# A change to a kernel

A Trainium2 kernel in Tile. Each change is traced through the code before it is run; then its result is given, and at the end why.

## The inputs

The reference program's inputs, by name, type and shape:

~~~text
x: float32 [8, 256, 32, 32]
L0_conv_g1: float32 [256]
L0_conv_b1: float32 [256]
L0_conv_wq: float32 [256, 256]
L0_conv_bq: float32 [256]
L0_conv_wk: float32 [256, 256]
L0_conv_bk: float32 [256]
L0_conv_wv: float32 [1024, 256]
L0_conv_bv: float32 [1024]
L0_conv_wp: float32 [256, 1024]
L0_conv_bp: float32 [256]
L0_conv_g2: float32 [256]
L0_conv_b2: float32 [256]
L0_conv_w1: float32 [1024, 256]
L0_conv_bb1: float32 [1024]
L0_conv_w2: float32 [256, 1024]
L0_conv_bb2: float32 [256]
L1_conv_w1: float32 [64, 256]
L1_conv_bn1_g: float32 [64]
L1_conv_bn1_b: float32 [64]
L1_conv_bn1_m: float32 [64]
L1_conv_bn1_v: float32 [64]
L1_conv_woff: float32 [27, 64, 3, 3]
L1_conv_boff: float32 [27]
L1_conv_w2: float32 [64, 64, 3, 3]
L1_conv_dcn_b: float32 [64]
L1_conv_bn2_g: float32 [64]
L1_conv_bn2_b: float32 [64]
L1_conv_bn2_m: float32 [64]
L1_conv_bn2_v: float32 [64]
L1_conv_w3: float32 [256, 64]
L1_conv_bn3_g: float32 [256]
L1_conv_bn3_b: float32 [256]
L1_conv_bn3_m: float32 [256]
L1_conv_bn3_v: float32 [256]
L2_conv_weights: float32 [256, 256, 3, 3]
L2_conv_gamma: float32 [256]
L2_conv_beta: float32 [256]
L3_conv_w_cv1: float32 [128, 256, 3, 3]
L3_conv_bn1_g: float32 [128]
L3_conv_bn1_b: float32 [128]
L3_conv_bn1_m: float32 [128]
L3_conv_bn1_v: float32 [128]
L3_conv_w_dw: float32 [128, 1, 3, 3]
L3_conv_b_dw: float32 [128]
L3_conv_ln_g: float32 [128]
L3_conv_ln_b: float32 [128]
L3_conv_w_inp: float32 [128, 128]
L3_conv_b_inp: float32 [128]
L3_conv_w_off: float32 [128, 72]
L3_conv_b_off: float32 [72]
L3_conv_w_msk: float32 [128, 36]
L3_conv_b_msk: float32 [36]
L3_conv_w_out: float32 [128, 256]
L3_conv_b_out: float32 [256]
L3_conv_bn2_g: float32 [256]
L3_conv_bn2_b: float32 [256]
L3_conv_bn2_m: float32 [256]
L3_conv_bn2_v: float32 [256]
~~~

## The kernel

This version passes the check below. Parts that the changes do not touch are left out, as marked.

~~~python
from contextlib import ExitStack
import concourse.bass as bass
import concourse.tile as tile
from concourse import mybir
from concourse.masks import make_identity
from concourse._compat import with_exitstack
F32 = mybir.dt.float32
BF16 = mybir.dt.bfloat16
I32 = mybir.dt.int32
I16 = mybir.dt.int16
AF = mybir.ActivationFunctionType
ALU = mybir.AluOpType
AX = mybir.AxisListType
PSUM = bass.MemoryType.PSUM
DRAM = bass.MemoryType.DRAM
P = 128
C = 256
H = W = 32
N = H * W
HALF = N // 2
NT = N // P
# ... lines 22 to 25 left out
PF = 1152
# ... lines 27 to 29 left out
CB = 64
K2 = 9
G3, GC = 4, 32
GK = G3 * K2
VW = W + 2
VF = (H + 4) * VW + 4
SB = 10
SR = SB * 3 * G3
QP = N // 4
# ... lines 39 to 48 left out
BN_L1A, BN_L1B, BN_L1C, BN_L3A, BN_L3B = 0, 1, 2, 4, 5
def interior(flat, rows=H, row0=0):
    o = (row0 + 1) * PW
    return flat[:, o : o + rows * PW].rearrange("c (r w) -> c r w", w=PW)[:, :, 1 : W + 1]
def tap(flat, t, rows, row0):
    o = (row0 + t // 3) * PW + t % 3
    return flat[:, o : o + rows * PW].rearrange("c (r w) -> c r w", w=PW)[:, :, 0:W]
def window(flat, sx, sy, rows=H, row0=0):
    o = (row0 + sy) * VW + sx
    return flat[:, o : o + rows * VW].rearrange("c (r w) -> c r w", w=VW)[:, :, 0:W]
def pixels(ap):
    return ap.rearrange("c (r w) -> c r w", w=W)
@with_exitstack
def conv_seq_kernel(ctx: ExitStack, tc: tile.TileContext, d: dict, out: bass.AP):
    nc = tc.nc
    x_in = d["x"]
    B = x_in.shape[0]
    const = ctx.enter_context(tc.tile_pool(name="const", bufs=1))
    dram = ctx.enter_context(tc.tile_pool(name="dram", bufs=1, space=DRAM))
# ... lines 68 to 70 left out
    ident = const.tile([P, P], F32, name="ident")
# ... lines 72 to 76 left out
    def col(name, i=0, n=1, p=P):
        o = COL[name] + i
        return vec[:p, o : o + n]
    bn_s = const.tile([P, 7], F32, name="bn_s")
# ... lines 81 to 89 left out
    shift_out = const.tile([P, 2], F32, name="shift_out")
# ... lines 91 to 104 left out
        nc.scalar.activation(s, var, AF.Sqrt, bias=eps)
# ... lines 106 to 112 left out
    with ExitStack() as s0:
# ... lines 114 to 166 left out
        def project_qk(b, g, i):
# ... lines 168 to 170 left out
            wt, scale, bias = ((wq, 4.0, bq4), (wk, 1.0, bk1))[which]
            cols = slice(h * HALF, (h + 1) * HALF)
# ... lines 173 to 201 left out
        def enter_max(m):
            b, g, h = m
            q, _ = qks[b, g]
# ... lines 205 to 219 left out
        avs, sums = {}, {}
# ... lines 221 to 247 left out
        def invert(m, i):
            cols = slice(i * P, (i + 1) * P)
            nc.vector.reciprocal(rows[m][:, cols], rows[m][:, cols])
        def scale(m, pair):
# ... lines 252 to 258 left out
        def add_projected(b, g, t, h):
# ... lines 260 to 265 left out
            xs = x[:, t, b, h * HALF : (h + 1) * HALF]
# ... lines 267 to 280 left out
        for n, m in enumerate(blocks):
            b, g, h = m
            t0 = n * NT
            i = groups.index((b, g)) + 1
            nxt = groups[i] if i < len(groups) else None
# ... lines 286 to 318 left out
        with tc.manual_schedule(engines={mybir.EngineType.PE, mybir.EngineType.Activation, mybir.EngineType.DVE, mybir.EngineType.Pool}):
# ... lines 320 to 328 left out
    acc_d = dram.tile([B, P, 2, N], I16, name="acc_d")
    scaling = const.tile([P, 2], F32, name="scaling")
    with ExitStack() as s1_:
# ... lines 332 to 359 left out
        ws = w.tile([P, 2, 9, C], BF16, name="ws")
        xbs = [w.tile([P, 2, PF], BF16, name=f"xb{i}") for i in range(2)]
        for t in xbs:
            nc.gpsimd.memset(t, 0.0)
        sb = s1_.enter_context(tc.tile_pool(name="b_sb", bufs=2))
        hp = s1_.enter_context(tc.tile_pool(name="b_h", bufs=12))
        one = s1_.enter_context(tc.tile_pool(name="b_one", bufs=1))
        gp = s1_.enter_context(tc.tile_pool(name="b_g", bufs=3))
        pm = s1_.enter_context(tc.tile_pool(name="b_pm", bufs=2, space=PSUM))
        po = s1_.enter_context(tc.tile_pool(name="b_po", bufs=1, space=PSUM))
        pl = s1_.enter_context(tc.tile_pool(name="b_pl", bufs=3, space=PSUM))
        px = s1_.enter_context(tc.tile_pool(name="b_px", bufs=1, space=PSUM))
        pc = s1_.enter_context(tc.tile_pool(name="b_pc", bufs=1, space=PSUM))
        def bank():
            return pl.tile([P, 512], F32, name="pl")
        def fold_norm():
            s2, t2 = batch_norm(1, col("g2", 0, 2), col("b2", 0, 2))
# ... lines 377 to 383 left out
            nc.vector.tensor_add(bb1, ps[:, 0:8], col("bb1", 0, 8))
# ... lines 385 to 387 left out
        def signs(t):
            wf = gp.tile([P, 9, C], F32, name="g")
            nc.sync.dma_start(wf, d["l2_w"][t * P : (t + 1) * P])
            nc.scalar.activation(ws[:, t], wf, AF.Sign)
            nc.scalar.activation(wf, wf, AF.Abs)
            size = w.tile([P, C], F32, name=f"size{t}")
            nc.vector.tensor_reduce(size, wf.rearrange("p k o -> p o k"), AX.X, ALU.add)
# ... lines 395 to 402 left out
        def hidden(b, h, ht):
# ... lines 404 to 407 left out
            nc.scalar.activation(hh, ps, AF.Relu, bias=bb1[:, ht : ht + 1])
            nc.vector.tensor_scalar_min(hh, hh, 6.0)
            hids[b, h, ht] = hh
        def mlp_out(b, h, t):
# ... lines 412 to 414 left out
            xs = x[:, t, b, h * HALF : (h + 1) * HALF]
            nc.vector.scalar_tensor_tensor(xs, ps, col("bb2", t), xs, ALU.add, ALU.add)
        def corners(pool, wpool, pos, mask, npts, order):
            shape = [P, NT, npts, 2]
            nc.vector.tensor_scalar(pos, pos, -1.0, float(H), ALU.max, ALU.min)
# ... lines 420 to 426 left out
            nc.vector.tensor_scalar_min(low, low, float(H - 1))
# ... lines 428 to 430 left out
            nc.vector.tensor_scalar(lo, hi, -1.0, 1.0, ALU.mult, ALU.add)
            iy, ix = order
            cell = pool.tile([P, NT, npts], F32, name="cell")
            nc.vector.scalar_tensor_tensor(cell, low[:, :, :, iy], float(PW), low[:, :, :, ix], ALU.mult, ALU.add)
            wts = wpool.tile([P, NT, npts, 4], F32, name="wts")
            wm = pool.tile([P, NT, npts], F32, name="wm")
            for dy, wy in ((0, lo), (1, hi)):
                nc.vector.tensor_mul(wm, wy[:, :, :, iy], mask)
# ... lines 439 to 448 left out
        def reduced(b):
# ... lines 450 to 453 left out
            for h in range(2):
                r = slice(h * CB, (h + 1) * CB)
                nc.scalar.activation(
                    interior(h1, H // 2, h * H // 2), pixels(ps[r, :]), AF.Relu, bias=twice[r, 1:2], scale=twice[r, 0:1],
                )
        def table(b):
            v = one.tile([P, NCH, CB], F32, name="v1")
            for c0, c1_ in ((0, 8), (8, NCH)):
                ps = bank()
                for ch in range(c0, c1_):
                    nc.tensor.transpose(ps[:, (ch - c0) * CB : (ch - c0 + 1) * CB], h1[:, ch * P : (ch + 1) * P], ident[:CB, :CB])
                nc.scalar.copy(v[:, c0:c1_, :].rearrange("p a c -> p (a c)"), ps[:, : (c1_ - c0) * CB])
# ... lines 466 to 468 left out
        def offsets(b):
            offc = one.tile([CB, HALF], F32, name="offc")
            ps = bank()
            for k in range(9):
                for h in range(2):
                    nc.tensor.matmul(
                        ps[32 * h : 32 * h + 32, :], woff[:, k, :], tap(h1, k, H // 2, h * H // 2), start=k == 0, stop=k == 8,
                    )
            nc.scalar.activation(offc, ps[:CB, :], AF.Identity, bias=boff)
            offs[b] = offc
        def places(b):
            offc = offs.pop(b)
            ps = bank()
            for t in range(4):
                nc.tensor.transpose(ps[:, t * CB : (t + 1) * CB], offc[:, t * P : (t + 1) * P], ident[:CB, :CB])
            mask = one.tile([P, NT, K2], F32, name="mask")
            pos = one.tile([P, NT, K2, 2], F32, name="pos")
            for h in range(2):
                off = ps[:, : 4 * CB].rearrange("p (t o) -> p t o", o=CB)[:, :, 32 * h : 32 * h + 27]
                ts = slice(4 * h, 4 * h + 4)
                nc.scalar.activation(mask[:, ts, :], off[:, :, 18:27], AF.Sigmoid)
                nc.vector.tensor_add(pos[:, ts], off[:, :, 0:18].rearrange("p t (k i) -> p t k i", i=2), grid[:, ts])
            cell, wtss[b] = corners(one, sb, pos, mask, K2, (0, 1))
            idxs[b] = sb.tile([P, NT, K2], I32, name="idx")
            nc.vector.tensor_scalar_add(idxs[b], cell, float(PW + 1))
        def gather(b, t):
            g = gp.tile([P, K2, 4 * CB], F32, name="g")
            for k in range(K2):
# ... lines 497 to 502 left out
        def sample(b, t):
            g = gs.pop((b, t))
            gv = g.rearrange("p k (q c) -> p (k q) c", c=CB)
            wt = wtss[b][:, t].rearrange("p k q -> p (k q)").unsqueeze(2).to_broadcast([P, K2 * 4, CB])
            nc.vector.tensor_mul(gv, gv, wt)
            nc.vector.tensor_add(g[:, :, 0 : 2 * CB], g[:, :, 0 : 2 * CB], g[:, :, 2 * CB :])
            s = sb.tile([P, K2, CB], F32, name="samp")
            nc.vector.tensor_add(s, g[:, :, 0:CB], g[:, :, CB : 2 * CB])
            samps[b, t] = s
        def turn(b, t):
            sf = samps.pop((b, t)).rearrange("p k c -> p (k c)")
            if t == 0:
                sts[b] = one.tile([P, 5, N], F32, name="st")
            st = sts[b]
            ps = bank()
            for i in range(4):
                nc.tensor.transpose(ps[:, i * P : (i + 1) * P], sf[:, i * P : (i + 1) * P], ident)
            if t % 4 == 0:
                xcs[b] = px.tile([P, HALF], F32, name="px")
            nc.tensor.transpose(xcs[b][:CB, (t % 4) * P : (t % 4 + 1) * P], sf[:, 512:576], ident)
            nc.scalar.copy(st[:, 0:4, t * P : (t + 1) * P], ps.rearrange("p (i n) -> p i n", n=P))
            if t % 4 == 3:
                nc.scalar.copy(st[:CB, 4, (t // 4) * HALF : (t // 4 + 1) * HALF], xcs.pop(b)[:CB, :])
        h2s = {}
        def contract(b):
            st = sts.pop(b)
# ... lines 529 to 535 left out
            h2s[b] = one.tile([P, HALF], F32, name="h2")
            nc.scalar.activation(h2s[b], ps, AF.Relu, bias=twice[:, 3:4], scale=twice[:, 2:3])
        def expand(b, t):
            h2 = h2s[b]
            pss = [bank() for _ in range(2)]
            for h in range(2):
                r = slice(h * CB, (h + 1) * CB)
                nc.tensor.matmul(pss[h], c3[r, t * P : (t + 1) * P], h2[r, :], start=True, stop=True)
            i = BN_L1C + t
            for h in range(2):
                xs = x[:, t, b, h * HALF : (h + 1) * HALF]
                nc.vector.scalar_tensor_tensor(xs, pss[h], bn_s[:, i : i + 1], xs, ALU.mult, ALU.add)
            xs = x[:, t, b, :]
            nc.scalar.activation(xs, xs, AF.Relu, bias=bn_t[:, i : i + 1])
        def sign(b):
            for t in range(2):
                nc.scalar.activation(interior(xbs[b % 2][:, t, :]), pixels(x[:, t, b, :]), AF.Sign)
        def convolve(b, o, h):
            ps = pc.tile([P, HALF], F32, name="pc")
            n = 0
            for t in range(2):
                for k in range(9):
                    nc.tensor.matmul(
                        ps, ws[:, t, k, o * P : (o + 1) * P], tap(xbs[b % 2][:, t, :], k, H // 2, h * H // 2),
                        start=n == 0, stop=n == 17,
                    )
                    n += 1
            nc.vector.bn_stats(stats[:, 2, o, 2 * b + h, :], ps)
            ac = sb.tile([P, HALF], I16, name="ac", bufs=3)
            nc.scalar.copy(ac, ps)
            nc.sync.dma_start(acc_d[b, :, o, h * HALF : (h + 1) * HALF], ac)
        PERIOD = 85.0
        pieces = []
        def at(time, f, *args):
            pieces.append((time, len(pieces), lambda: f(*args)))
        for b in range(B):
            t0 = b * PERIOD
            for i in range(8):
                at(t0 + 3.5 * i, hidden, b, 0, i)
                at(t0 + 28 + 3.5 * i, hidden, b, 1, i)
            for t in range(2):
                at(t0 + 34 + 7 * t, mlp_out, b, 0, t)
                at(t0 + 60 + 4 * t, mlp_out, b, 1, t)
            at(t0 + 69, reduced, b)
            at(t0 + 72, offsets, b)
            at(t0 + 74, table, b)
            at(t0 + 77, places, b)
            for t in range(NT):
                at(t0 + 80 + 0.01 * t, gather, b, t)
                at(t0 + 98 + 9.9 * t, sample, b, t)
                at(t0 + 104 + 9.9 * t, turn, b, t)
            at(t0 + 178, contract, b)
            for t in range(2):
                at(t0 + 182 + 4 * t, expand, b, t)
            tc0 = ((3.6, 5.6, 6.6)[b] if b < 3 else 8) * PERIOD + (4 + 18 * (b - 3) if b > 2 else 0)
            if b == B - 1:
                tc0 = t0 + 190
            at(tc0 - 2, sign, b)
            for i, (o, h) in enumerate(((0, 0), (0, 1), (1, 0), (1, 1))):
                at(tc0 + (10 if b < 3 else 4.5) * i, convolve, b, o, h)
        with tc.manual_schedule(engines={mybir.EngineType.PE, mybir.EngineType.Activation, mybir.EngineType.DVE, mybir.EngineType.Pool}):
            bb1 = fold_norm()
            sizes = [signs(t) for t in range(2)]
            at(50.0, scale_signs, sizes)
            for _, _, f in sorted(pieces, key=lambda p: p[:2]):
                f()
        s3, t3 = batch_norm(2, col("gamma", 0, 2), col("beta", 0, 2), pre=scaling)
    with ExitStack() as s3_:
        w = s3_.enter_context(tc.tile_pool(name="d_w", bufs=1))
        wc = w.tile([P, 2, 9, P], F32, name="wc")
        nc.sync.dma_start(wc, d["l3_wcv1"].rearrange("(t p) k o -> p t k o", p=P))
        winp = w.tile([P, P], F32, name="winp")
        nc.sync.dma_start(winp, d["l3_winp"])
        wout = w.tile([P, C], F32, name="wout")
        nc.sync.dma_start(wout, d["l3_wout"])
        binp = w.tile([P, 1], F32, name="binp")
        nc.sync.dma_start(binp, d["l3_binp"].unsqueeze(1))
        wom0 = w.tile([P, 3 * GK], F32, name="wom0")
        nc.sync.dma_start(wom0, d["l3_wom"])
        bom0 = w.tile([P, 3 * GK], F32, name="bom0")
        nc.sync.dma_start(bom0, d["l3_bom"].partition_broadcast(P))
        wom = w.tile([P, 3 * GK], F32, name="wom")
        bom = w.tile([P, 3 * GK], F32, name="bom")
        for src, dst in ((wom0, wom), (bom0, bom)):
            for i in range(2):
                nc.vector.tensor_copy(
                    dst[:, i * GK : (i + 1) * GK].rearrange("p (k g) -> p g k", g=G3),
                    src[:, i : 2 * GK : 2].rearrange("p (g k) -> p g k", k=K2),
                )
            nc.vector.tensor_copy(
                dst[:, 2 * GK :].rearrange("p (k g) -> p g k", g=G3), src[:, 2 * GK :].rearrange("p (g k) -> p g k", k=K2),
            )
        center = w.tile([P, P], F32, name="center")
# ... lines 629 to 649 stand in the diff
            return pp.tile([P, 512], F32, name="ps")
        group = w.tile([P, G3], F32, name="group")
# ... lines 652 to 810 stand in the diff
        nc.tensor.transpose(ps[:1, :P], most, ident)
        far = const.tile([1, 1], F32, name="far")
        nc.vector.tensor_reduce(far, ps[:1, :P], AX.X, ALU.max)
        nc.vector.tensor_scalar(far, far, 1.0, None, ALU.is_gt)
        flag = const.tile([1, 1], I32, name="flag")
        nc.vector.tensor_copy(flag, far)
    with tc.If(nc.values_load(flag[0:1, 0:1]) > 0):
        with ExitStack() as s3_:
            w = s3_.enter_context(tc.tile_pool(name="d_w", bufs=1))
            wc = w.tile([P, 2, 9, P], F32, name="wc")
            nc.sync.dma_start(wc, d["l3_wcv1"].rearrange("(t p) k o -> p t k o", p=P))
            winp = w.tile([P, P], F32, name="winp")
            nc.sync.dma_start(winp, d["l3_winp"])
            wom = w.tile([P, 3 * GK], F32, name="wom")
            nc.sync.dma_start(wom, d["l3_wom"])
            wout = w.tile([P, C], F32, name="wout")
            nc.sync.dma_start(wout, d["l3_wout"])
            binp = w.tile([1, P], F32, name="binp")
            nc.sync.dma_start(binp, d["l3_binp"].unsqueeze(0))
            inside = w.tile([1, PF], F32, name="inside")
            nc.sync.dma_start(inside, d["inside"].unsqueeze(0))
            bom = w.tile([P, 3 * GK], F32, name="bom")
            nc.sync.dma_start(bom, d["l3_bom"].partition_broadcast(P))
            grid = w.tile([P, NT, GK, 2], F32, name="grid3")
            nc.sync.dma_start(grid, d["grid3"])
            first = w.tile([P, GK], F32, name="first")
            nc.sync.dma_start(first, d["first"].partition_broadcast(P))
            mean_w = w.tile([P, P], F32, name="mean_w")
            nc.vector.memset(mean_w, 1.0 / P)
            xpad = w.tile([P, 2, PF], F32, name="xpad")
            nc.gpsimd.memset(xpad, 0.0)
            h3s = [w.tile([P, PF], F32, name=f"h3_{i}") for i in range(2)]
            for t in h3s:
                nc.gpsimd.memset(t, 0.0)
            sb = s3_.enter_context(tc.tile_pool(name="d_sb", bufs=2))
            one = s3_.enter_context(tc.tile_pool(name="d_one", bufs=1))
            gp = s3_.enter_context(tc.tile_pool(name="d_g", bufs=6))
            pp = s3_.enter_context(tc.tile_pool(name="d_ps", bufs=8, space=PSUM))
            def bank3():
                return pp.tile([P, 512], F32, name="ps")
            def l3_front(b):
                for t in range(2):
                    nc.scalar.copy(interior(xpad[:, t, :]), pixels(x[:, t, b, :]))
                h3 = h3s[b % 2]
                for h in range(2):
                    ps = bank3()
                    n = 0
                    for t in range(2):
                        for k in range(9):
                            nc.tensor.matmul(
                                ps, wc[:, t, k, :], tap(xpad[:, t, :], k, H // 2, h * H // 2), start=n == 0, stop=n == 17,
                            )
                            n += 1
                    nc.scalar.activation(
                        interior(h3, H // 2, h * H // 2), pixels(ps), AF.Silu,
                        bias=bn_t[:, BN_L3A : BN_L3A + 1], scale=bn_s[:, BN_L3A : BN_L3A + 1],
                    )
                v = sb.tile([P, NCH, P], F32, name="v3")
                for c0 in range(0, NCH, 4):
                    c1_ = min(c0 + 4, NCH)
                    ps = bank3()
                    for ch in range(c0, c1_):
                        dst = ps[:, (ch - c0) * P : (ch - c0 + 1) * P]
                        nc.tensor.matmul(dst, h3[:, ch * P : (ch + 1) * P], winp, start=True, stop=False)
                        nc.tensor.matmul(dst, inside[:, ch * P : (ch + 1) * P], binp, start=False, stop=True)
                    nc.vector.tensor_copy(v[:, c0:c1_, :].rearrange("p a c -> p (a c)"), ps[:, : (c1_ - c0) * P])
                table = dram.tile([G3 * TR, 4 * GC], F32, name=f"table3_{b}")
                for g in range(G3):
                    for i, (dy, dx) in enumerate(CORNERS):
                        write_table(table[g * TR : (g + 1) * TR, i * GC : (i + 1) * GC], v[:, :, g * GC : (g + 1) * GC], dy * PW + dx)
                dw = one.tile([P, N], F32, name="dw")
                dwv = pixels(dw)
                nc.vector.tensor_scalar(dwv, tap(h3, 0, H, 0), col("w_dw", 0), col("b_dw"), ALU.mult, ALU.add)
                for k in range(1, 9):
                    nc.vector.scalar_tensor_tensor(dwv, tap(h3, k, H, 0), col("w_dw", k), dwv, ALU.mult, ALU.add)
                ge = one.tile([P, N], F32, name="ge")
                for h in range(2):
                    cols = slice(h * HALF, (h + 1) * HALF)
                    ps = bank3()
                    nc.tensor.matmul(ps, mean_w, dw[:, cols], start=True, stop=True)
                    nc.vector.tensor_sub(dw[:, cols], dw[:, cols], ps)
                    sq = sb.tile([P, HALF], F32, name="sq")
                    nc.scalar.activation(sq, dw[:, cols], AF.Square)
                    ps = bank3()
                    nc.tensor.matmul(ps, mean_w, sq, start=True, stop=True)
                    nc.scalar.activation(sq, ps, AF.Sqrt, bias=eps)
                    nc.vector.reciprocal(sq, sq)
                    nc.vector.tensor_mul(dw[:, cols], dw[:, cols], sq)
                nc.scalar.activation(ge, dw, AF.Gelu, bias=col("ln_b"), scale=col("ln_g"))
                om = one.tile([P, NT, 3 * GK], F32, name="om")
                for h in range(2):
                    ps = bank3()
                    for t in range(4):
                        nc.tensor.matmul(
                            ps[:, t * 108 : (t + 1) * 108], ge[:, (4 * h + t) * P : (4 * h + t + 1) * P], wom, start=True, stop=True,
                        )
                    nc.vector.tensor_add(
                        om[:, 4 * h : 4 * h + 4, :], ps[:, :432].rearrange("p (t o) -> p t o", o=108),
                        bom.unsqueeze(1).to_broadcast([P, 4, 108]),
                    )
                mask = one.tile([P, NT, GK], F32, name="mask")
                top = one.tile([P, NT, G3], F32, name="top")
                for t in range(NT):
                    mt = om[:, t, 2 * GK :].rearrange("p (g k) -> p g k", k=K2)
                    nc.vector.tensor_reduce(top[:, t, :], mt, AX.X, ALU.max)
                    nc.vector.tensor_sub(
                        mask[:, t, :].rearrange("p (g k) -> p g k", k=K2), mt, top[:, t, :].unsqueeze(2).to_broadcast([P, G3, K2]),
                    )
                nc.scalar.activation(mask, mask, AF.Exp)
                mv_ = mask.rearrange("p t (g k) -> p (t g) k", k=K2)
                tv = top.rearrange("p t g -> p (t g)")
                nc.vector.tensor_reduce(tv, mv_, AX.X, ALU.add)
                nc.vector.reciprocal(tv, tv)
                nc.vector.tensor_mul(mv_, mv_, tv.unsqueeze(2).to_broadcast([P, NT * G3, K2]))
                pos = one.tile([P, NT, GK, 2], F32, name="pos")
                nc.vector.tensor_add(pos, om[:, :, 0 : 2 * GK].rearrange("p t (k i) -> p t k i", i=2), grid)
                cell, wts = corners(one, sb, pos, mask, GK, (1, 0))
                idx = sb.tile([P, NT, GK], I32, name="idx")
                nc.vector.tensor_add(idx, cell, first.unsqueeze(1).to_broadcast([P, NT, GK]))
                return table, idx, wts
            def l3_back(b, table, idx, wts):
                for h in range(2):
                    psT = bank3()
                    for tt in range(4):
                        t = 4 * h + tt
                        o = sb.tile([P, G3, GC], F32, name="o")
                        for g in range(G3):
                            gt = gp.tile([P, K2, 4 * GC], F32, name="g")
                            for k in range(K2):
                                nc.gpsimd.indirect_dma_start(
                                    out=gt[:, k, :], out_offset=None, in_=table,
                                    in_offset=bass.IndirectOffsetOnAxis(ap=idx[:, t, g * K2 + k : g * K2 + k + 1], axis=0),
                                )
                            gv = gt.rearrange("p k (q c) -> p (k q) c", c=GC)
                            wt = wts[:, t, g * K2 : (g + 1) * K2, :].rearrange("p k q -> p (k q)")
                            nc.vector.tensor_mul(gv, gv, wt.unsqueeze(2).to_broadcast([P, K2 * 4, GC]))
                            nc.vector.tensor_reduce(o[:, g, :], gv.rearrange("p n c -> p c n"), AX.X, ALU.add)
                        nc.tensor.transpose(psT[:, tt * P : (tt + 1) * P], o.rearrange("p g c -> p (g c)"), ident)
                    oT = sb.tile([P, HALF], F32, name="oT")
                    nc.scalar.copy(oT, psT)
                    res = sb.tile([P, 2, HALF], F32, name="res")
                    for t in range(2):
                        ps = bank3()
                        nc.tensor.matmul(ps, wout[:, t * P : (t + 1) * P], oT, start=True, stop=True)
                        i = BN_L3B + t
                        nc.scalar.activation(res[:, t, :], ps, AF.Silu, bias=shift_out[:, t : t + 1], scale=bn_s[:, i : i + 1])
                    nc.vector.tensor_add(res, res, x[:, :, b, h * HALF : (h + 1) * HALF])
                    nc.sync.dma_start(
                        out[b].rearrange("(t p) h w -> p t (h w)", p=P)[:, :, h * HALF : (h + 1) * HALF], res,
                    )
            ahead = l3_front(0)
            for b in range(B):
                front = l3_front(b + 1) if b + 1 < B else None
                l3_back(b, *ahead)
                ahead = front
def _layout(inputs):
# ... lines 967 to 977 left out
    def cols(a, n):
# ... lines 979 to 981 left out
    def folded(letter):
        return np.concatenate(
            [cols(l1["bn1_" + letter], 1), cols(l1["bn2_" + letter], 1), cols(l1["bn3_" + letter], 2),
             cols(l3["bn1_" + letter], 1), cols(l3["bn2_" + letter], 2)], 1)
    packed = {
        "g1": cols(l0["g1"], 2), "b1": cols(l0["b1"], 2), "bq": cols(heads32(l0["bq"]), 4), "bk": cols(heads32(l0["bk"]), 4),
        "bp": cols(l0["bp"], 2), "g2": cols(l0["g2"], 2), "b2": cols(l0["b2"], 2), "bb1": cols(l0["bb1"], 8),
        "bb2": cols(l0["bb2"], 2), "bn_g": folded("g"), "bn_b": folded("b"), "bn_m": folded("m"), "bn_v": folded("v"),
        "boff": cols(l1["boff"], 1), "dcn_b": cols(l1["dcn_b"], 1), "gamma": cols(l2["gamma"], 2), "beta": cols(l2["beta"], 2),
        "b_dw": cols(l3["b_dw"], 1), "ln_g": cols(l3["ln_g"], 1), "ln_b": cols(l3["ln_b"], 1),
        "w_dw": l3["w_dw"].reshape(P, 9), "b_out": cols(l3["b_out"], 2),
    }
    pix = np.arange(N).reshape(NT, P).T
    row, column = pix // W, pix % W
    k = np.arange(K2)
    grid1 = np.stack([row[:, :, None] - 1 + k // 3, column[:, :, None] - 1 + k % 3], -1).astype(f)
    grid3 = np.stack([column[:, :, None] - 1 + k // 3, row[:, :, None] - 1 + k % 3], -1).astype(f)
    inside = np.zeros(PF, f)
    inside[: 34 * PW].reshape(34, PW)[1:33, 1:33] = 1.0
    first = (np.repeat(np.arange(G3), K2) * TR + PW + 1).astype(f)
    a = {
# ... lines 1003 to 1013 left out
        "vec": np.concatenate([packed[name] for name, _ in _COLS], 1),
        "grid1": grid1, "grid3": np.tile(grid3, (1, 1, G3, 1)), "inside": inside, "first": first,
# ... lines 1016 to 1031 left out
~~~

## The check

Each version is built for the chip and then run in the instruction-level simulator with its race detector on. The run must end, and the outputs must be finite and agree with the reference within bounds. A version can fail by a data race, a semaphore race, a deadlock, NaN or inf, wrong values, a read of memory that it has not written, or a refusal by the build. The simulator fills memory that was never written with NaN and refuses most reads of bytes that still belong to an earlier tile. Tile gives a tile its slot at its first write; tiles of one tag take their slots in the order in which the code first writes them, while other ready work may be reordered; a deadlock over slots is found when the kernel is built.

## Change 1, to the kernel above

~~~diff
--- before.py
+++ after.py
@@ -629,21 +629,22 @@
         nc.vector.tensor_scalar_add(center, ident, -1.0 / P)
         mean_w = w.tile([P, 32], F32, name="mean_w")
         nc.vector.memset(mean_w, 1.0 / P)
-        ones3 = w.tile([P, P], F32, name="ones3")
-        nc.vector.memset(ones3, 1.0)
+        row3 = w.tile([P, 4, P], F32, name="row3")
+        for j in range(4):
+            nc.vector.tensor_copy(row3[:, j, :], ident[:, 32 * j : 32 * j + 1].to_broadcast([P, P]))
         identb = w.tile([P, P], BF16, name="identb")
         nc.vector.tensor_copy(identb, ident)
-        xpad = w.tile([P, 2, PF], F32, name="xpad")
-        nc.gpsimd.memset(xpad, 0.0)
+        xpads = [w.tile([P, 2, PF], F32, name=f"xpad{i}") for i in range(2)]
         h3s = [w.tile([P, PF], F32, name=f"h3_{i}") for i in range(2)]
         v3s = [w.tile([P, VF], F32, name=f"v3_{i}") for i in range(2)]
-        for t in h3s + v3s:
+        for t in xpads + h3s + v3s:
             nc.gpsimd.memset(t, 0.0)
         largest = w.tile([P, B], F32, name="largest")
         sb = s3_.enter_context(tc.tile_pool(name="d_sb", bufs=2))
         one = s3_.enter_context(tc.tile_pool(name="d_one", bufs=1))
         gp = s3_.enter_context(tc.tile_pool(name="d_g", bufs=4))
-        pp = s3_.enter_context(tc.tile_pool(name="d_ps", bufs=2, space=PSUM))
+        pp = s3_.enter_context(tc.tile_pool(name="d_ps", bufs=1, space=PSUM))
+        pc = s3_.enter_context(tc.tile_pool(name="d_pc", bufs=1, space=PSUM))
         pw = s3_.enter_context(tc.tile_pool(name="d_pw", bufs=2, space=PSUM))
         pa = s3_.enter_context(tc.tile_pool(name="d_pa", bufs=1, space=PSUM))
         def bank3():
@@ -652,159 +653,228 @@
         nc.vector.tensor_reduce(group, ident.rearrange("p (g c) -> p g c", c=GC), AX.X, ALU.add)
         sel = w.tile([SR, SB, P], BF16, name="sel")
         for s in range(SB):
-            spread = sb.tile([P, SB, 3, G3], F32, name="spread")
+            spread = one.tile([P, SB, 3, G3], F32, name="spread")
             nc.vector.memset(spread, 0.0)
             nc.vector.tensor_copy(spread[:, s], group.unsqueeze(1).to_broadcast([P, 3, G3]))
             ps = bank3()
             nc.tensor.transpose(ps[:SR, :P], spread.rearrange("p s q g -> p (s q g)"), ident)
             nc.vector.tensor_copy(sel[:, s, :], ps[:SR, :P])
-        def front(b):
-            ac = sb.tile([P, 2, N], I16, name="ac")
-            nc.sync.dma_start(ac, acc_d[b])
-            for t in range(2):
-                xs = x[:, t, b, :]
-                nc.vector.scalar_tensor_tensor(xs, ac[:, t, :], s3[:, t : t + 1], xs, ALU.mult, ALU.add)
-                nc.vector.tensor_scalar_add(xs, xs, t3[:, t : t + 1])
-                nc.scalar.copy(interior(xpad[:, t, :]), pixels(xs))
-            h3, v3 = h3s[b % 2], v3s[b % 2]
-            for h in range(2):
-                ps = bank3()
-                n = 0
-                for t in range(2):
-                    for k in range(9):
-                        nc.tensor.matmul(
-                            ps, wc[:, t, k, :], tap(xpad[:, t, :], k, H // 2, h * H // 2), start=n == 0, stop=n == 17,
-                        )
-                        n += 1
+        convs, dws, sqs, rss, oms, hats, masks, tops, wss, mxs, pts, partss, wTs, accs, sums3, held = ({} for _ in range(16))
+        def settle(b, t):
+            if t == 0:
+                accs[b] = one.tile([P, 2, N], I16, name="ac")
+                nc.sync.dma_start(accs[b], acc_d[b])
+            xs = x[:, t, b, :]
+            nc.vector.scalar_tensor_tensor(xs, accs[b][:, t, :], s3[:, t : t + 1], xs, ALU.mult, ALU.add)
+            nc.scalar.activation(xs, xs, AF.Identity, bias=t3[:, t : t + 1])
+            nc.scalar.copy(interior(xpads[b % 2][:, t, :]), pixels(xs))
+        def convolve3(b, h, i):
+            if i == 0:
+                convs[b, h] = pc.tile([P, HALF], F32, name="pc")
+            ps = convs[b, h]
+            for n in range(3 * i, 3 * i + 3):
+                t, k = divmod(n, 9)
+                nc.tensor.matmul(
+                    ps, wc[:, t, k, :], tap(xpads[b % 2][:, t, :], k, H // 2, h * H // 2), start=n == 0, stop=n == 17,
+                )
+            if i == 5:
                 nc.scalar.activation(
-                    interior(h3, H // 2, h * H // 2), pixels(ps), AF.Silu,
+                    interior(h3s[b % 2], H // 2, h * H // 2), pixels(convs.pop((b, h))), AF.Silu,
                     bias=bn_t[:, BN_L3A : BN_L3A + 1], scale=bn_s[:, BN_L3A : BN_L3A + 1],
                 )
-            for h in range(2):
-                ps = bank3()
-                nc.tensor.matmul(ps, winp, tap(h3, 4, H // 2, h * H // 2), start=True, stop=True)
-                nc.scalar.activation(window(v3, 2, 2, H // 2, h * H // 2), pixels(ps), AF.Identity, bias=binp)
-            dw = one.tile([P, N], F32, name="dw")
-            dwv = pixels(dw)
-            nc.vector.tensor_scalar(dwv, tap(h3, 0, H, 0), col("w_dw", 0), col("b_dw"), ALU.mult, ALU.add)
-            for k in range(1, 9):
+        def values3(b, h):
+            ps = bank3()
+            nc.tensor.matmul(ps, winp, tap(h3s[b % 2], 4, H // 2, h * H // 2), start=True, stop=True)
+            nc.scalar.activation(window(v3s[b % 2], 2, 2, H // 2, h * H // 2), pixels(ps), AF.Identity, bias=binp)
+        def depthwise(b, k):
+            h3 = h3s[b % 2]
+            if k == 0:
+                dws[b] = one.tile([P, N], F32, name="dw")
+                nc.vector.tensor_scalar(pixels(dws[b]), tap(h3, 0, H, 0), col("w_dw", 0), col("b_dw"), ALU.mult, ALU.add)
+            else:
+                dwv = pixels(dws[b])
                 nc.vector.scalar_tensor_tensor(dwv, tap(h3, k, H, 0), col("w_dw", k), dwv, ALU.mult, ALU.add)
-            ce = one.tile([P, N], F32, name="ce")
-            sq = one.tile([P, N], F32, name="sq")
-            for h in range(2):
-                cols = slice(h * HALF, (h + 1) * HALF)
-                ps = bank3()
-                nc.tensor.matmul(ps, center, dw[:, cols], start=True, stop=True)
-                nc.scalar.copy(ce[:, cols], ps)
-                nc.scalar.activation(sq[:, cols], ps, AF.Square)
+        def centered(b, h):
+            if h == 0:
+                sqs[b] = one.tile([P, N], F32, name="sq")
+            cols = slice(h * HALF, (h + 1) * HALF)
+            ps = bank3()
+            nc.tensor.matmul(ps, center, dws[b][:, cols], start=True, stop=True)
+            nc.scalar.copy(dws[b][:, cols], ps)
+            nc.scalar.activation(sqs[b][:, cols], ps, AF.Square)
+        def deviation(b):
+            sq = sqs.pop(b)
             ps = bank3()
             for j in range(4):
                 nc.tensor.matmul(ps[32 * j : 32 * j + 32, :QP], mean_w, sq[:, j * QP : (j + 1) * QP], start=True, stop=True)
             rs = one.tile([P, QP], F32, name="rs")
             nc.scalar.activation(rs, ps[:, :QP], AF.Sqrt, bias=eps)
             nc.vector.reciprocal(rs, rs)
-            for j in range(4):
-                ps = bank3()
-                nc.tensor.matmul(ps[:, :QP], ones3[32 * j : 32 * j + 1, :], rs[32 * j : 32 * j + 1, :], start=True, stop=True)
-                cols = slice(j * QP, (j + 1) * QP)
-                nc.vector.tensor_mul(ce[:, cols], ps[:, :QP], ce[:, cols])
-            ge = dw
-            nc.scalar.activation(ge, ce, AF.Gelu, bias=col("ln_b"), scale=col("ln_g"))
-            om = one.tile([P, NT, 3 * GK], F32, name="om")
-            for h in range(2):
-                ps = bank3()
-                for t in range(4):
-                    nc.tensor.matmul(
-                        ps[:, t * 108 : (t + 1) * 108], ge[:, (4 * h + t) * P : (4 * h + t + 1) * P], wom, start=True, stop=True,
-                    )
-                nc.vector.tensor_add(
-                    om[:, 4 * h : 4 * h + 4, :], ps[:, :432].rearrange("p (t o) -> p t o", o=108),
-                    bom.unsqueeze(1).to_broadcast([P, 4, 108]),
+            rss[b] = rs
+        def normalise(b, h):
+            rs, cols = rss[b], slice(h * HALF, (h + 1) * HALF)
+            ps = bank3()
+            for i in range(2):
+                nc.tensor.matmul(ps[:, i * QP : (i + 1) * QP], row3[:, 2 * h + i, :], rs, start=True, stop=True)
+            nc.vector.tensor_mul(dws[b][:, cols], ps, dws[b][:, cols])
+        def gelu(b):
+            nc.scalar.activation(dws[b], dws[b], AF.Gelu, bias=col("ln_b"), scale=col("ln_g"))
+        def offsets3(b, h):
+            if h == 0:
+                oms[b] = one.tile([P, NT, 3 * GK], F32, name="om")
+            ps = bank3()
+            for t in range(4):
+                nc.tensor.matmul(
+                    ps[:, t * 108 : (t + 1) * 108], dws[b][:, (4 * h + t) * P : (4 * h + t + 1) * P], wom, start=True, stop=True,
                 )
-            off = om[:, :, : 2 * GK]
+            nc.vector.tensor_add(
+                oms[b][:, 4 * h : 4 * h + 4, :], ps[:, :432].rearrange("p (t o) -> p t o", o=108),
+                bom.unsqueeze(1).to_broadcast([P, 4, 108]),
+            )
+        def by_point(ap):
+            return ap.rearrange("p t (k g) -> p t k g", g=G3)
+        def by_group(ap):
+            return ap.rearrange("p t (k g) -> p t g k", g=G3)
+        def exponent(b):
+            off, mt = oms[b][:, :, : 2 * GK], oms[b][:, :, 2 * GK :]
+            tops[b] = one.tile([P, NT, G3], F32, name="top")
+            masks[b] = one.tile([P, NT, GK], F32, name="mask")
+            nc.vector.tensor_reduce(tops[b], by_group(mt), AX.X, ALU.max)
+            nc.vector.tensor_sub(by_point(masks[b]), by_point(mt), tops[b].unsqueeze(2).to_broadcast([P, NT, K2, G3]))
+            nc.scalar.activation(masks[b], masks[b], AF.Exp)
             hat = one.tile([P, 3, NT, 2 * GK], F32, name="hat")
+            nc.scalar.activation(hat[:, 1], off, AF.Abs)
             nc.scalar.activation(hat[:, 0], off, AF.Relu, scale=-1.0)
             nc.scalar.activation(hat[:, 2], off, AF.Relu)
-            nc.scalar.activation(hat[:, 1], off, AF.Abs)
+            hats[b] = hat
+        def softmax3(b):
+            top, mk = tops.pop(b), by_point(masks[b])
+            nc.vector.tensor_reduce(top, by_group(masks[b]), AX.X, ALU.add)
+            nc.vector.reciprocal(top, top)
+            nc.vector.tensor_mul(mk, mk, top.unsqueeze(2).to_broadcast([P, NT, K2, G3]))
+        def middle(b):
+            hat = hats[b]
             nc.vector.tensor_reduce(largest[:, b : b + 1], hat[:, 1].rearrange("p t o -> p (t o)"), AX.X, ALU.max)
             nc.vector.tensor_scalar(hat[:, 1], hat[:, 1], -1.0, 1.0, ALU.mult, ALU.add)
-            mt = om[:, :, 2 * GK :].rearrange("p t (k g) -> p t k g", g=G3)
-            top = one.tile([P, NT, G3], F32, name="top")
-            mask = one.tile([P, NT, GK], F32, name="mask")
-            mk = mask.rearrange("p t (k g) -> p t k g", g=G3)
-            tb = top.unsqueeze(2).to_broadcast([P, NT, K2, G3])
-            nc.vector.tensor_reduce(top, mt.rearrange("p t k g -> p t g k"), AX.X, ALU.max)
-            nc.vector.tensor_sub(mk, mt, tb)
-            nc.scalar.activation(mask, mask, AF.Exp)
-            nc.vector.tensor_reduce(top, mk.rearrange("p t k g -> p t g k"), AX.X, ALU.add)
-            nc.vector.reciprocal(top, top)
-            nc.vector.tensor_mul(mk, mk, tb)
-            ws = one.tile([P, NT, 5, 5 * G3], F32, name="ws")
-            nc.vector.memset(ws, 0.0)
-            mx = one.tile([P, 3, NT, GK], F32, name="mx")
-            nc.vector.tensor_mul(mx, hat[:, :, :, :GK], mask.unsqueeze(1).to_broadcast([P, 3, NT, GK]))
-            for i in range(3):
-                pt = one.tile([P, 3, NT, GK], F32, name="pt", bufs=2)
-                nc.vector.tensor_mul(pt, hat[:, :, :, GK:], mx[:, i].unsqueeze(1).to_broadcast([P, 3, NT, GK]))
-                for j in range(3):
-                    win = ws[:, :, i : i + 3, j * G3 : (j + 3) * G3]
-                    nc.vector.tensor_add(win, win, pt[:, j].rearrange("p t (a c) -> p t a c", a=3))
-            parts = one.tile([P, NT, 25, 3, G3], BF16, name="parts")
-            wv_ = ws.rearrange("p t a (c g) -> p t (a c) g", g=G3)
-            for i in range(3):
-                nc.scalar.copy(parts[:, :, :, i, :], wv_)
-                if i < 2:
-                    nc.vector.tensor_sub(wv_, wv_, parts[:, :, :, i, :])
-            wT = sb.tile([SR, 3, N], BF16, name="wT")
-            pf = parts.rearrange("p t s q g -> p t (s q g)")
-            for i in range(3):
-                r = SR if i < 2 else 300 - 2 * SR
-                ps = pp.tile([P, N], BF16, name="ps")
-                for t in range(NT):
-                    nc.tensor.transpose(ps[:r, t * P : (t + 1) * P], pf[:, t, i * SR : i * SR + r], identb)
-                nc.scalar.copy(wT[:r, i, :], ps[:r, :])
-            return v3, wT
-        def back(b, v3, wT):
-            acc = pa.tile([P, N], F32, name="acc")
-            part = sb.tile([P, N], F32, name="part")
-            on_pe = [s for s in range(25) if s % 5 in (1, 3)]
-            on_pool = [s for s in range(25) if s not in on_pe]
-            held = None
-            for s in range(25):
-                i, r = divmod(s, SB)
-                k = SR if i < 2 else 300 - 2 * SR
-                ps = pw.tile([P, N], F32, name="pw")
-                for h in range(2):
-                    cols = slice(h * HALF, (h + 1) * HALF)
-                    nc.tensor.matmul(ps[:, cols], sel[:k, r, :], wT[:k, i, cols], start=True, stop=True)
-                pr = gp.tile([P, N], F32, name="pr")
-                nc.vector.tensor_mul(pixels(pr), pixels(ps), window(v3, s // 5, s % 5))
-                if s in on_pe:
-                    for h in range(2):
-                        cols = slice(h * HALF, (h + 1) * HALF)
-                        nc.tensor.matmul(acc[:, cols], ident, pr[:, cols], start=s == on_pe[0], stop=s == on_pe[-1])
-                elif s == on_pool[0]:
-                    held = pr
-                elif s == on_pool[1]:
-                    nc.gpsimd.tensor_add(part, held, pr)
-                else:
-                    nc.gpsimd.tensor_add(part, part, pr)
-            nc.vector.tensor_add(part, acc, part)
+            wss[b] = one.tile([P, NT, 5, 5 * G3], F32, name="ws")
+            nc.gpsimd.memset(wss[b], 0.0)
+            mxs[b] = one.tile([P, 3, NT, GK], F32, name="mx")
+        def by_x(b):
+            nc.vector.tensor_mul(mxs[b], hats[b][:, :, :, :GK], masks[b].unsqueeze(1).to_broadcast([P, 3, NT, GK]))
+        def by_xy(b, i):
+            pts[b] = one.tile([P, 3, NT, GK], F32, name="pt")
+            nc.vector.tensor_mul(pts[b], hats[b][:, :, :, GK:], mxs[b][:, i].unsqueeze(1).to_broadcast([P, 3, NT, GK]))
+        def place(b, i, j):
+            win = wss[b][:, :, i : i + 3, j * G3 : (j + 3) * G3]
+            nc.vector.tensor_add(win, win, pts[b][:, j].rearrange("p t (a c) -> p t a c", a=3))
+        def cut(b, i):
+            if i == 0:
+                partss[b] = one.tile([P, NT, 25, 3, G3], BF16, name="parts")
+            wv_ = wss[b].rearrange("p t a (c g) -> p t (a c) g", g=G3)
+            nc.scalar.copy(partss[b][:, :, :, i, :], wv_)
+            if i < 2:
+                nc.vector.tensor_sub(wv_, wv_, partss[b][:, :, :, i, :])
+        def turn3(b, i):
+            if i == 0:
+                wTs[b] = sb.tile([SR, 3, N], BF16, name="wT")
+            pf = partss[b].rearrange("p t s q g -> p t (s q g)")
+            r = SR if i < 2 else 300 - 2 * SR
+            ps = pp.tile([P, N], BF16, name="ps")
+            for t in range(NT):
+                nc.tensor.transpose(ps[:r, t * P : (t + 1) * P], pf[:, t, i * SR : i * SR + r], identb)
+            nc.scalar.copy(wTs[b][:r, i, :], ps[:r, :])
+        ON_PE = [s for s in range(25) if s % 3 == 1]
+        weights3, prods = {}, {}
+        def spread3(b, s):
+            i, r = divmod(s, SB)
+            k = SR if i < 2 else 300 - 2 * SR
+            ps = pw.tile([P, N], F32, name="pw")
             for h in range(2):
                 cols = slice(h * HALF, (h + 1) * HALF)
-                res = sb.tile([P, 2, HALF], F32, name="res")
-                for t in range(2):
-                    ps = bank3()
-                    nc.tensor.matmul(ps, wout[:, t * P : (t + 1) * P], part[:, cols], start=True, stop=True)
-                    i = BN_L3B + t
-                    nc.scalar.activation(res[:, t, :], ps, AF.Silu, bias=shift_out[:, t : t + 1], scale=bn_s[:, i : i + 1])
+                nc.tensor.matmul(ps[:, cols], sel[:k, r, :], wTs[b][:k, i, cols], start=True, stop=True)
+            weights3[b, s] = ps
+        def product(b, s):
+            pr = gp.tile([P, N], F32, name="pr")
+            nc.vector.tensor_mul(pixels(pr), pixels(weights3.pop((b, s))), window(v3s[b % 2], s // 5, s % 5))
+            if s in ON_PE:
+                prods[b, s] = pr
+            elif b not in held and b not in sums3:
+                held[b] = pr
+            elif b not in sums3:
+                sums3[b] = sb.tile([P, N], F32, name="part")
+                nc.gpsimd.tensor_add(sums3[b], held[b], pr)
+            else:
+                nc.gpsimd.tensor_add(sums3[b], sums3[b], pr)
+        sums_pe = {}
+        def accumulate(b, s):
+            if s == ON_PE[0]:
+                sums_pe[b] = pa.tile([P, N], F32, name="acc")
+            pr = prods.pop((b, s))
+            for h in range(2):
+                cols = slice(h * HALF, (h + 1) * HALF)
+                nc.tensor.matmul(sums_pe[b][:, cols], ident, pr[:, cols], start=s == ON_PE[0], stop=s == ON_PE[-1])
+        def join(b):
+            nc.vector.tensor_add(sums3[b], sums_pe.pop(b), sums3[b])
+        ress = {}
+        def finish(b, h, t):
+            cols = slice(h * HALF, (h + 1) * HALF)
+            if t == 0:
+                ress[b, h] = sb.tile([P, 2, HALF], F32, name="res")
+            res = ress[b, h]
+            ps = bank3()
+            nc.tensor.matmul(ps, wout[:, t * P : (t + 1) * P], sums3[b][:, cols], start=True, stop=True)
+            i = BN_L3B + t
+            nc.scalar.activation(res[:, t, :], ps, AF.Silu, bias=shift_out[:, t : t + 1], scale=bn_s[:, i : i + 1])
+            if t == 1:
                 nc.gpsimd.tensor_add(res, res, x[:, :, b, cols])
                 nc.sync.dma_start(out[b].rearrange("(t p) h w -> p t (h w)", p=P)[:, :, cols], res)
-        ahead = front(0)
+        TURN = 76.0
+        pieces = []
+        def at(time, f, *args):
+            pieces.append((time, len(pieces), lambda: f(*args)))
         for b in range(B):
-            nxt = front(b + 1) if b + 1 < B else None
-            back(b, *ahead)
-            ahead = nxt
+            t0 = b * TURN
+            for t in range(2):
+                at(t0 - 2 * TURN - 8 + 3 * t, settle, b, t)
+            for h in range(2):
+                for i in range(6):
+                    at(t0 - 2 * TURN + 6.2 * (6 * h + i), convolve3, b, h, i)
+                at(t0 - TURN + 2 + 3 * h, values3, b, h)
+            a0 = t0 - TURN
+            for k in range(9):
+                at(a0 + 1.5 + 3 * k, depthwise, b, k)
+            for h in range(2):
+                at(a0 + 29 + 2 * h, centered, b, h)
+            at(a0 + 34, deviation, b)
+            for h in range(2):
+                at(a0 + 40 + 2 * h, normalise, b, h)
+            at(a0 + 42.5, gelu, b)
+            for h in range(2):
+                at(a0 + 46 + 2 * h, offsets3, b, h)
+            at(a0 + 48.5, exponent, b)
+            at(a0 + 51, middle, b)
+            at(a0 + 53, softmax3, b)
+            at(a0 + 54.5, by_x, b)
+            for i in range(3):
+                at(a0 + 56 + 4 * i, by_xy, b, i)
+                for j in range(3):
+                    at(a0 + 57 + 4 * i + j, place, b, i, j)
+            for i in range(3):
+                at(a0 + 69 + 1.2 * i, cut, b, i)
+                at(a0 + 72.5 + 1.2 * i, turn3, b, i)
+            for s in range(25):
+                tp = t0 + (0.6 + 2.8 * s if s < 10 else 28.5 + 1.95 * (s - 10) if s < 20 else 49.2 + 4.4 * (s - 20))
+                at(tp - 1.5, spread3, b, s)
+                at(tp, product, b, s)
+                if s in ON_PE:
+                    at(tp + 3, accumulate, b, s)
+            at(t0 + TURN - 3, join, b)
+            for h in range(2):
+                for t in range(2):
+                    at(t0 + TURN + 0.5 + 4 * h + 2 * t, finish, b, h, t)
+        with tc.manual_schedule(engines={mybir.EngineType.PE, mybir.EngineType.Activation, mybir.EngineType.DVE, mybir.EngineType.Pool}):
+            for _, _, f in sorted(pieces, key=lambda p: p[:2]):
+                f()
         most = w.tile([P, 1], F32, name="most")
         nc.vector.tensor_reduce(most, largest, AX.X, ALU.max)
         ps = bank3()
~~~

### Trace

1. Hunks in order.
- Hunk 1: `ones3` becomes `row3` [128,4,128] fp32; `xpad` becomes two `xpads`; PSUM pool `d_ps` goes from 2 bufs to 1; a new PSUM pool `d_pc` has 1 buf.
- Hunk 2a: `spread` moves from `sb` to `one`.
- Hunk 2b: `front` is cut into pieces. `ac` moves to `one`, `ce` is dropped and `dw` is reused in place, `pt` drops to 1 buf, the `ws` memset moves to GpSimd, and `normalise` uses `row3`.
- Hunk 2c: `back` is cut into pieces, and `ON_PE` becomes `s % 3 == 1`.
- Hunk 2d: the pieces are sorted by time and traced under `tc.manual_schedule`.

2. PSUM banks. `ps` is 2 KiB ([128,512] fp32 or [128,1024] bf16): 1 bank. `pc`: 1. `pw` is 4 KiB × 2 bufs: 4. `acc`: 2. The total is 8 of 8, against 2+4+2 = 8 before, so it fits.

3. SBUF change per partition. Added: one `xpad` 2·1152·4 = 9216, and `row3` 2048 − 512 = 1536. Removed: `ce` 4096, one `ac` 4096, one `pt` 3·8·36·4 = 3456, one `spread` 480. The net is 10752 − 12128 = −1376 bytes.

4. Does `normalise` keep the values? `row3[p,j,m] = ident[p,32j]`, so the product gives `out[m,n] = rs[32j,n]`, as the old single-row matmul did. `deviation` writes all four quadrants of `ps[:, :QP]`, so all 128 rows of `rs` are finite and 0·rs adds nothing. For h=1, j = 2,3 fill columns 0:256 and 256:512, matching `dw` columns 512:1024. The Trainium skill, PSUM — Partial Sum Buffer, states that a starting matmul clears the written-bits of the bank and leaves the data, so the first 256 columns survive. `tensor_mul` has one PSUM input.

5. In-place `dw`. `centered(b,h)` reads `dws[b][:, cols]` into PSUM and copies back the same columns; `center` mixes partitions only. `gelu` at a0+42.5 follows `normalise` h=1 at a0+42, and `offsets3` starts at a0+46. The values equal the old `ce` path.

6. Persistent buffers, traced in sorted order with T = 76 and t0 = 76b.
- `xpads[b%2]`: `settle(b)` writes at t0−160 and t0−157. `convolve3(b)` reads from t0−152 to t0−152+68.2 = t0−83.8. `settle(b+2)` writes at t0−8, after those reads.
- `h3s[b%2]`: Silu at t0−121 (h=0) and t0−83.8 (h=1). Reads run from t0−74.5 (`depthwise` k=0) to t0−50.5. The next write, from b+2, is at t0+31.
- `v3s[b%2]`: written at t0−74 and t0−71. Products read from t0+0.6 to t0+49.2+17.6 = t0+66.8. Image b+2 writes at t0+78.
- `x[:, :, b]` is settled long before `finish` reads it.
No buffer is overwritten while a reader is still to be traced.

7. Single-slot tags in `one`, last use by b against first write by b+1 (76 later). `ac`: t0−157 against t0−84. `dw`: a0+48 against a0+77.5. `sq`: a0+34 against a0+105. `rs`: a0+42. `om`, `top`, `mask`: used until a0+54.5 at the latest. `hat` and `mx`: a0+64. `ws`: a0+71.4 against a0+127. `parts`: a0+74.9 against a0+145. `pt`: `by_xy` at 56, 60, 64, with `place` at 57–59, 61–63, 65–67, so each `pt` is consumed before the next is written, all on DVE. Every release is traced before the next first write.

8. `mxs[b]` is created in `middle` and written in `by_x` (54.5), after `softmax3` (53). `by_x` reads `hat[:,1]` after `middle` (51) turns it into 1−|off|, and `largest` is reduced before that line. `top.unsqueeze(2)` broadcasts over k as the old `tb` did.

9. One-slot `ps`. Each user (`values3`, `centered`, `deviation`, `normalise`, `offsets3`, `turn3`, `finish`) writes and drains the tile inside one call, so no later piece holds it. `centered` has two ScalarE reads, on one engine. After the schedule, `bank3()` finds the slot released. `pc`: h=0 holds it from t0−152 to −121, h=1 from −114.8 to −83.8, and b+1 starts at −76. The 18-matmul group owns its bank, so interleaved `start=True` matmuls elsewhere do not clear its bits.

10. `pw`, 2 slots. The spacing of tp is 2.8, 2.7, 1.95, then 46.05→49.2, then 4.4, all above 1.5. `product(s)` at tp(s) therefore precedes `spread3(s+1)`, and at most one tile is pending in trace order. `wT` (2 slots) is written at t0−3.5, −2.3, −1.1, before `spread3(b,0)` at t0−0.9; b−1's last read is at t0−10.7.

11. `pr`, 4 slots, allocated in order of s. Non-PE products are consumed at once by GpSimd, except `held`. With s=0 held and s=1 on PE, s=2 at 6.2 adds `held + pr` into `part`. `accumulate(1)` at 6.4 frees pr1, before pr5 at 14.6. In the dense stretch pr10 is made at 28.5 and accumulated at 31.5, while pr14 comes at 36.3. pr19 (46.05) is freed at 49.05, and pr22 (58) at 61. Three live tiles at most. The branch test holds: after s=2, `b in sums3`, so the last branch runs.

12. The sum. `ON_PE` = 1,4,…,22 (8 terms); the other 17 go to `part`, giving 25. `start` is at s=1 and `stop` at s=22, each half in its own bank. `join(b)` at t0+73 frees `acc` before `accumulate(b+1,1)` at t0+76+6.4. `part` has 2 slots: `finish(b)` reads until t0+82.5, b+1 writes the other slot at t0+82.2, and b+2 comes at t0+158.2. `res` has 2 slots: h=0 leaves at +78.5 and h=1 at +82.5, 74 before reuse. `wTs[:k, i]` with k=60 for i=2 matches r = 300−240 = 60 rows written.

13. Operands and queues. GpSimd touches only SBUF: the `xpads`, `h3s`, `v3s` and `ws` memsets and adds on `part`, `pr`, `res`, `x`. `activation(xs, xs, AF.Identity, bias=t3[:, t:t+1])` takes a [128,1] fp32 pointer. The dict unpack has 16 names for `range(16)`. The `ac` load waits only on DVE reads a turn earlier, and those do not wait on any output store, so the sync queue forms no cycle. No hand-written semaphore is added or removed. The lines defining `batch_norm` and `PW` are left out.

14. Weighing. Every wait, for data or for a slot, points to an instruction traced earlier, so the fixed per-engine order admits no cycle. Space fits, and no value changes beyond summation order. The riskiest new access is the single `ps` bank shared by seven pieces, alongside the `v3s` overwrite. The first is closed by each piece draining its tile in the same call. The second is closed by `at(t0 - TURN + 2 + 3 * h, values3, b, h)`, which puts b+2's write at t0+78, after the last product at t0+66.8. The forecast is a pass.

Verdict before the run: it passes the check (chance of passing: 85 in 100).

### Result

The version passed the check. It also gave the right result on a Trainium2 chip.

## Why change 1 passed

A near version failed with a data race:

~~~text
PsumBankConflict: PSUM bank conflict (core 0): PE WRITE(ps_26298) and the earlier PE WRITE(ps_26298) both use PSUM bank 0, partitions 0-31, and nothing orders them: the earlier instruction is PE instruction #10424 and engine PE is only synchronized with PE instructions through #10420. PSUM collision: two Tensor Engine matmuls from different row tiles (stationary operands at SBUF partitions 0 and 32, tiling mode 32x128) write the same PSUM bank quadrant (partitions 0-127 and 0-127) without ordering. The PE array runs different row tiles of one tiling mode concurrently; on trn2 this is NRT error 1004 (PSUM_COLLISION) at 4 or more fp32 columns per matmul and silently wrong sums at 1-2 columns.
[cut]
~~~

From that version to this one:

~~~diff
--- before.py
+++ after.py
@@ -630,6 +630,7 @@
         mean_w = w.tile([P, 32], F32, name="mean_w")
         nc.vector.memset(mean_w, 1.0 / P)
-        ones3 = w.tile([P, P], F32, name="ones3")
-        nc.vector.memset(ones3, 1.0)
+        row3 = w.tile([P, 4, P], F32, name="row3")
+        for j in range(4):
+            nc.vector.tensor_copy(row3[:, j, :], ident[:, 32 * j : 32 * j + 1].to_broadcast([P, P]))
         identb = w.tile([P, P], BF16, name="identb")
         nc.vector.tensor_copy(identb, ident)
@@ -715,6 +716,5 @@
             ps = bank3()
             for i in range(2):
-                r = 32 * (2 * h + i)
-                nc.tensor.matmul(ps[:, i * QP : (i + 1) * QP], ones3[r : r + 1, :], rs[r : r + 1, :], start=True, stop=True)
+                nc.tensor.matmul(ps[:, i * QP : (i + 1) * QP], row3[:, 2 * h + i, :], rs, start=True, stop=True)
             nc.vector.tensor_mul(dws[b][:, cols], ps, dws[b][:, cols])
         def gelu(b):
~~~

The weak spot was `normalise`. The base kernel took a fresh `bank3()` for each single-row matmul, so no two row tiles wrote one `ps` tile. The change puts two matmuls into one tile, at columns 0:256 and 256:512.

In the near version these read `ones3[r : r + 1, :]` and `rs[r : r + 1, :]` with `r = 32 * (2 * h + i)`, which is 0 and 32 for h=0. The message names stationary operands at partitions 0 and 32, both writing `ps_26298` in bank 0. The version that passed differs only in these matmuls and in the tile they read, so this is that pair.

The rule comes from the message and from the Trainium skill, PSUM — Partial Sum Buffer, which agree: different row tiles of one tiling mode run concurrently and must not write the same bank and quadrant unordered, even at disjoint columns. At 4 or more fp32 columns this raises error 1004; here there are 256. No chip run of the near version is shown.

The line that holds is `nc.tensor.matmul(ps[:, i * QP : (i + 1) * QP], row3[:, 2 * h + i, :], rs, ...)`. Both operands span all 128 partitions from partition 0, so both matmuls use the same tile. `row3[p, j, m] = ident[p, 32j]` selects the row by value, which needs all of `rs` finite; `deviation` writes all four quadrants.

The trace in hindsight. The forecast was right. The main risk was closed only in part. Step 4 proved the values and the written-bits of the two `normalise` matmuls, but never asked whether they sit in different row tiles. Step 14 ranked slot reuse of `ps` and the `v3s` overwrite as riskiest instead. Steps 6 to 12 carried the ordering, and their times recount correctly.

Step 13 is false in "waits only on DVE reads a turn earlier": the load also reads `acc_d[b]`, which the stores in `convolve` write.

Step 14's "fixed per-engine order" rested on assumed `manual_schedule` behaviour, whose engine set omits the sync queue. The result shows no slot deadlock and that the eight banks fit.

To carry over. When a change merges matmuls that had a PSUM tile each into one bank, compare the start partitions of their stationary operands. Different row tiles of one tiling mode must not write one bank and quadrant unordered: separate banks or a full 128-partition operand cure this; disjoint columns do not separate them.
